# A change to a kernel

A Trainium2 kernel in raw Bass. Each change is traced through the code before it is run; then its result is given, and at the end why.

## The inputs

From the reference program:

~~~python
kernel_name = 'mk_metaformer_d4_conv_nhwc128_r4_e77193'
~~~

The reference program's inputs, by name, type and shape:

~~~text
x: float32 [2, 32, 32, 32]
L0_conv_in_proj_w: float32 [128, 32]
L0_conv_conv_w: float32 [64, 1, 3, 3]
L0_conv_conv_b: float32 [64]
L0_conv_x_proj_w: float32 [4, 40, 64]
L0_conv_dt_projs_w: float32 [4, 64, 8]
L0_conv_dt_projs_b: float32 [4, 64]
L0_conv_A_logs: float32 [256, 16]
L0_conv_Ds: float32 [256]
L0_conv_ln_w: float32 [64]
L0_conv_ln_b: float32 [64]
L0_conv_out_proj_w: float32 [32, 64]
L0_ffn_W: float32 [32, 32]
L0_ffn_V: float32 [32, 32]
L0_ffn_gamma: float32 [32]
L0_ffn_beta: float32 [32]
L1_conv_W: float32 [3, 3, 32, 32]
L1_conv_beta: float32 [3]
L1_conv_v: float32 [3]
L1_conv_bias: float32 [3]
L1_ffn_gate_w: float32 [16, 32]
L1_ffn_gate_b: float32 [16]
L1_ffn_weight1: float32 [16, 33, 128]
L1_ffn_weight2: float32 [16, 129, 32]
L2_conv_coefs: float32 [32, 32, 15]
L2_conv_bias: float32 [1, 1, 1, 32]
L2_conv_diag_bias: float32 [1, 1, 1, 32]
L2_ffn_W: float32 [32, 32]
L2_ffn_V: float32 [32, 32]
L2_ffn_gamma: float32 [32]
L2_ffn_beta: float32 [32]
L3_conv_Wq: float32 [32, 32]
L3_conv_Wk: float32 [32, 32]
L3_conv_Wv: float32 [32, 32]
L3_conv_pos1: float32 [1, 1, 2, 64, 64]
L3_conv_pos2: float32 [1, 1, 2, 16, 16]
L3_conv_pos3: float32 [1, 1, 2, 256, 256]
L3_conv_pos4: float32 [1, 1, 2, 4, 4]
L3_conv_Wo: float32 [32, 32]
L3_conv_bo: float32 [32]
L3_ffn_gate_w: float32 [16, 32]
L3_ffn_gate_b: float32 [16]
L3_ffn_weight1: float32 [16, 33, 128]
L3_ffn_weight2: float32 [16, 129, 32]
~~~

## The kernel

This version passes the check below. Parts that the changes do not touch are left out, as marked.

~~~python
import itertools
import numpy as np
import concourse.bass as bass
from concourse import mybir
from contextlib import ExitStack
F32 = mybir.dt.float32
BF16 = mybir.dt.bfloat16
I32 = mybir.dt.int32
ACT = mybir.ActivationFunctionType
ALU = mybir.AluOpType
AX_X = mybir.AxisListType.X
NB, SIDE, C = 2, 32, 32
T = SIDE * SIDE
R = NB * C
D = 64
NS = 16
WIN = 8
NW = (SIDE // WIN) ** 2
POS = WIN * WIN
L = NB * POS
RANK = 8
BANK = 512
E, HID, TOPK = 16, 128, 8
MARK = -3e38
NLEV = 5
# ... lines 26 to 43 left out
def build_program(nc, io):
    with ExitStack() as ctx:
        sig = Signals(nc, ctx)
        chain_n = {"dve": 0, "act": 0, "pool": 0}
        def sb(name, shape, dt=F32, stack=ctx):
            return stack.enter_context(nc.sbuf_tensor(name, shape, dt))
# ... lines 50 to 57 left out
        ident = sb("ident", [128, 128])
# ... lines 59 to 63 left out
        xn = xn_one[0:R]
        xn_tok = sb("xn_tok", [128, T // 128, R])
# ... lines 66 to 69 left out
        def keep_streaming(pe, dump, n):
            for _ in range(n):
                pe.matmul(dump, stream[:, 0:128], stream[:], start=True, stop=True)
# ... lines 73 to 141 left out
            def wait_out(self, eng, h=1):
                eng.wait_ge(sig["ln_out"], 2 * self.k + h + 1)
            def wait_tokens(self, eng):
                eng.wait_ge(sig["ln_scaled"], 2 * self.k + 2)
        with ExitStack() as st:
# ... lines 147 to 166 left out
            with ExitStack() as s2:
# ... lines 168 to 177 left out
                acc = sb("acc", [128, SIDE // 2, SIDE], stack=s2)
                pick_f = y_l[0:96, 0:2].rearrange("p k w d -> p (k w d)").rearrange("p (n m) -> p n m", n=NS)
                with ExitStack() as s3:
                    p_a = ps("p_a", [128, T], stack=s3)
# ... lines 182 to 185 left out
                    norm = Norm(p_a, p_b, eps6, x_tok)
# ... lines 187 to 191 left out
                    with nc.Block() as block:
                        @block.sync
                        def _(sp):
# ... lines 195 to 199 left out
                            for t, n in ((w_bc, "w_bc"), (xw, "xw"), (dtw, "dtw"), (b_dt, "b_dt"), (perm, "perm"),
                                         (skip, "skip"), (pick_f, "pick"), (w_out, "w_out"),
                                         (ln_w, "ln_w"), (ln_b, "ln_b"), (unperm, "unperm")):
                                sp.dma_start(t[:] if t is not pick_f else t, io[n]).then_inc(sig["load_scan"], 16)
                            sp.wait_ge(sig["load_scan"], 16 * 11)
# ... lines 205 to 219 left out
                        def _(pe):
# ... lines 221 to 232 left out
                            for h in range(2):
                                c = slice(h * BANK, (h + 1) * BANK)
                                norm.wait_out(pe, h)
                                pe.matmul(p_v[:, c], w_in[:, 0], xn[:, c], start=True, stop=True).then_inc(sig["xv"], 1)
# ... lines 237 to 247 left out
                        def _(dve):
# ... lines 249 to 258 left out
                            dve.scalar_tensor_tensor(acc[:], tap_rows(8, MID, MID), w_conv[:, 8:9], acc[:], ALU.mult, ALU.add).then_inc(sig["conv_lower"], 1)
# ... lines 260 to 288 left out
                with ExitStack() as s3:
                    p_t = ps("p_t", [L, NW * D], stack=s3)
                    p_w = ps("p_w", [128, 128], stack=s3)
                    p_s = ps("p_s", [128, 4, BANK], stack=s3)
                    NPAIR = NW // 2
                    with nc.Block() as block:
# ... lines 295 to 305 left out
                        def _(pe):
                            for w in range(NW):
                                for b in range(NB):
                                    rows = slice(b * D, (b + 1) * D)
# ... lines 310 to 331 left out
                        def _(dve):
# ... lines 333 to 336 left out
                            for back in range(2):
                                rows = slice(back * D, (back + 1) * D)
# ... lines 339 to 344 left out
                        def _(act):
                            act.activation(ln_one[:, 0:1], ln_one[:, 0:1], ACT.Ln, bias=1.0)
                            act.activation(ln_one[:, 1:2], ln_one[:, 1:2], ACT.Exp).then_inc(sig["ln_one"], 1)
                            for i in range(1, NPAIR, 2):
                                act.wait_ge(sig["seq_made"], i + 1)
                                copy_seq(i, act.copy).then_inc(sig["seq_copied_odd"], 1)
                with ExitStack() as s3:
# ... lines 352 to 362 left out
                    with nc.Block() as block:
# ... lines 364 to 377 left out
                        def _(act):
                            act.wait_ge(sig["ln_one"], 1)
                            for i in range(NCH):
                                k, c = cols(i)
                                act.wait_ge(sig["step_made"], i + 1)
                                act.activation(ex[:, k, c], p_d[:, i % 4], ACT.Abs, bias=b_dt[:, k:k + 1]).then_inc(sig["abs"], 1)
                                act.activation(above[:, k, c], p_d[:, i % 4], ACT.Relu, bias=b_dt[:, k:k + 1]).then_inc(sig["step_read"], 1)
                                act.wait_ge(sig["abs"], i + 1)
                                act.activation(ex[:, k, c], ex[:, k, c], ACT.Exp, scale=-1.0).then_inc(sig["exp_neg"], 1)
# ... lines 387 to 390 left out
                            for i in range(NCH):
                                k, c = cols(i)
                                act.activation(step[:, k, c], ex[:, k, c], ACT.Ln, bias=1.0).then_inc(sig["log1"], 1)
# ... lines 394 to 427 left out
                        def _(sp):
                            for i, s in enumerate(("part_hi", "part_mid", "part_lo")):
                                sp.wait_ge(sig[s], 4)
                                for k in range(2):
                                    for dst, row in ((b_parts, 0), (c_parts, 32)):
                                        sp.dma_start(dst[32 * i:32 * i + 32, k], part[i][k * R + row:k * R + row + 32]).then_inc(sig["parts_stacked"], 16)
                            sp.wait_ge(sig["parts_stacked"], 192)
            with ExitStack() as s2:
                UC = NW * L // 2
# ... lines 437 to 452 left out
                p_o = p_bb[:, 1]
# ... lines 454 to 473 left out
                with nc.Block() as block:
                    @block.tensor
                    def _(pe):
# ... lines 477 to 541 left out
                        for h in range(2):
                            pe.wait_ge(sig["y_normed"], h + 1)
                            for w in range(HW8 * h, HW8 * (h + 1)):
                                for b in range(NB):
                                    rows = slice(b * POS, (b + 1) * POS)
# ... lines 547 to 556 left out
                    def _(act):
                        def read_y(g):
                            act.wait_ge(sig["y_summed"], (g + 1) * NS)
                            act.copy(group_out(g, 0, HW8), group_in(0, HW8)).then_inc(sig["y_read"], 1)
                        def decays(u):
# ... lines 562 to 566 left out
                            src = step[:, k, c0:c0 + UC].rearrange("p (w l) -> p w l", l=L)
# ... lines 568 to 571 left out
                            act.activation(dst[:, :, 1:L], src[:, :, 1:L], ACT.Exp, scale=decay[:, k, n:n + 1]).then_inc(sig["d_a"], 1)
# ... lines 573 to 598 left out
                        def roots(h):
                            w = slice(HW8 * h, HW8 * (h + 1))
                            act.wait_ge(sig["y_sqsum"], h + 1)
                            act.activation(stat[:, 2, w], stat[:, 1, w], ACT.Sqrt, bias=eps5[:, 0:1], scale=1.0 / D).then_inc(sig["y_sd"], 1)
                        def scale_shift(h):
                            act.wait_ge(sig["y_turned"], h + 1)
                            for wy in (2 * h, 2 * h + 1):
                                src = p_img[:, 4 * wy * POS:(4 * wy + 4) * POS].rearrange("p (w y x) -> p y w x", w=4, y=WIN)
                                dst = y_img[:, WIN * wy:WIN * wy + WIN].rearrange("p y (w x) -> p y w x", w=4)
                                act.activation(dst, src, ACT.Identity, bias=ln_b[:, 0:1], scale=ln_w[:, 0:1]).then_inc(sig["y_scaled"], 1)
                        squares(0)
                        roots(0)
                        for i, w in enumerate((0, 4)):
                            act.wait_ge(sig["y_last"], i + 1)
                            act.copy(group_out(3, w, 4), group_in(w, 4)).then_inc(sig["y_last_read"], 1)
# ... lines 614 to 618 left out
                    def _(dve):
# ... lines 620 to 636 left out
                        half = lambda h: slice(HW8 * h, HW8 * (h + 1))
                        spread = lambda n, w: stat[:, n, w].rearrange("p (w a) -> p w a", a=1).broadcast_to([L, HW8, D])
                        def centre(h, src):
# ... lines 640 to 642 left out
                            dve.tensor_tensor(y_tok[:, w], src, spread(0, w), ALU.subtract).then_inc(sig["y_centred"], 1)
                        def normalise(h):
                            w = half(h)
                            dve.wait_ge(sig["y_squared"], h + 1)
                            dve.tensor_reduce(stat[:, 1, w], y_sq[:, w], AX_X, ALU.add).then_inc(sig["y_sqsum"], 1)
# ... lines 648 to 690 left out
def more(nc, io, loc):
    ctx, sig, sb, ps, chain, unchain, Norm = (loc[k] for k in ("ctx", "sig", "sb", "ps", "chain", "unchain", "Norm"))
    keep_streaming, stream = loc["keep_streaming"], loc["stream"]
    x, xn, ident, eps5, eps6, ones64, xn_tok = (loc[k] for k in ("x", "xn", "ident", "eps5", "eps6", "ones64", "xn_tok"))
    xn_one = loc["xn_one"]
    ln_sq = loc["ln_sq"]
    def halves():
        return [(h, slice(h * BANK, (h + 1) * BANK)) for h in range(2)]
    def recurrent(tag, swept, use, beside):
# ... lines 700 to 702 left out
        with ExitStack() as st:
# ... lines 704 to 711 left out
            with ExitStack() as s2:
                p_a = ps(tag + "p_a", [128, T], stack=s2)
# ... lines 714 to 717 left out
                norm = Norm(p_a, p_b, eps5)
                with nc.Block() as block:
                    @block.sync
                    def _(sp):
                        for t, src in ((w, io[tag + "_W"]), (v, io[tag + "_V"]), (gb, io[tag + "_gb"])):
                            sp.dma_start(t[:], src).then_inc(s("load"), 16)
                        beside.load(sp)
                        sp.wait_ge(*at("load", 48))
                    @block.tensor
                    def _(pe):
# ... lines 728 to 731 left out
                        norm.wait_out(pe, 1)
                        for h, c in halves():
                            for b in range(NB):
                                rows = slice(b * C, (b + 1) * C)
# ... lines 736 to 747 left out
                    def _(dve):
# ... lines 749 to 757 left out
                        dve.wait_ge(*at("sd", 1))
# ... lines 759 to 768 left out
                    def _(act):
                        norm.act(act)
                        act.wait_ge(*at("stats", 1))
                        act.activation(mv[hi, 4:5], mv[hi, 1:2], ACT.Sqrt, bias=eps5[hi, 0:1]).then_inc(s("sd"), 1)
# ... lines 773 to 780 left out
            with ExitStack() as s2:
                p_z = ps(tag + "p_z", [128, 2, BANK], stack=s2)
                if not swept:
# ... lines 784 to 787 left out
                    with nc.Block() as block:
                        @block.tensor
                        def _(pe):
# ... lines 791 to 806 left out
                            ns, columns = next(others)
                            for t in range(T):
# ... lines 809 to 814 left out
                                if t == BULK + 5:
                                    assert not columns
                                    others = itertools.chain(others, front.pe_bulk(pe))
                                    ns, columns = next(others, (0, 0))
                                if t > HALF + 4 and columns and goes(ns, columns):
                                    beats.append((ns, columns + 8))
                                    ns, columns = next(others, (0, 0))
                                    continue
                                if t > HALF + 4 and not columns:
                                    ns, columns = next(others, (0, 0))
# ... lines 825 to 845 left out
                else:
# ... lines 847 to 863 left out
                    with nc.Block() as block:
# ... lines 865 to 908 left out
                        def _(dve):
# ... lines 910 to 918 left out
                            dve.tensor_reduce(count[:], differ[:].rearrange("p n b -> p (n b)"), AX_X, ALU.max).then_inc(s("differ"), 1)
# ... lines 920 to 925 left out
            with nc.Block() as block:
# ... lines 927 to 935 left out
                def _(act):
                    act.activation(xn[C:R], by_batch[0:C, 1:T + 1, 1], ACT.Copy).then_inc(s("moved"), 1)
    with ExitStack() as st:
# ... lines 939 to 954 left out
        class Filter:
            def load(self, sp):
                sp.dma_start(wf[:], io["bin_w"]).then_inc(sig["load_bin"], 16)
                sp.dma_start(sc[:], io["bin_s"]).then_inc(sig["load_bin"], 16)
# ... lines 959 to 964 left out
            def dve_spread(self, dve, link, p):
                dve.wait_ge(sig["load_bin"], 32)
                dve.tensor_reduce(sm[:, 0:1], wf[:], AX_X, ALU.add).then_inc(sig["w_sum"], 1)
# ... lines 968 to 971 left out
            def act_root(self, act, p):
                act.wait_ge(sig["w_sqtotal"], 1)
                act.activation(sm[:, 3:4], p[0:R, T - 1:T], ACT.Sqrt, scale=1.0 / N_ALL).then_inc(sig["w_sd"], 1)
# ... lines 975 to 980 left out
            def dve_solve(self, dve, link, p):
# ... lines 982 to 997 left out
                for k in range(NLEV):
# ... lines 999 to 1001 left out
                    rows = row[:].rearrange("p (a b) -> p a b", a=1).broadcast_to([R, NLEV, NLEV + 1])
# ... lines 1003 to 1022 left out
        p_a = ps("b1p_a", [128, T], stack=st)
        p_b = ps("b1p_b", [128, T], stack=st)
        p_c = ps("b1p_c", [128, 2, BANK], stack=st)
        PART = BANK // 2
        norm = Norm(p_a, p_b, eps6)
# ... lines 1028 to 1030 left out
        with nc.Block() as block:
# ... lines 1032 to 1035 left out
            def _(pe):
                norm.pe(pe, 11)
                norm.wait_out(pe)
# ... lines 1039 to 1050 left out
            def _(act):
# ... lines 1052 to 1056 left out
                act.copy(further, inner).then_inc(sig["acts_further"], 1)
            @block.vector
            def _(dve):
                link = chain(dve, "dve")
                norm.dve(dve)
                norm.wait_out(dve)
                for n in range(NACT):
                    dve.tensor_scalar(sg[:, n], xn[:], shift(n), -0.5, ALU.add, ALU.add).then_inc(sig["act_in"], 1)
# ... lines 1065 to 1080 left out
    def experts(tag, use):
# ... lines 1082 to 1084 left out
        G = NB * E
        NTG = T // 128
        with ExitStack() as st:
# ... lines 1088 to 1106 left out
            p_a = ps(tag + "p_a", [128, T], stack=st)
# ... lines 1108 to 1110 left out
            norm = Norm(p_a, p_b, eps5)
            p_l = p_l2[0:G].rearrange("p h n -> p (h n)")
            p_m = p_a[0:G]
            p_pool, p_e, p_r = p_a[0:R, 0:G], p_b[0:C, BANK:BANK + G], p_a[0:G, BANK:BANK + C]
            p_x = [p_l2[h * R:(h + 1) * R, h] for h in range(2)]
            PER = NTG // 2
            with nc.Block() as block:
                @block.sync
                def _(sp):
                    for t, n in ((gate, tag + "_gate"), (w1, tag + "_w1"), (w2, tag + "_w2"), (b2, tag + "_b2"), (own, "own")):
                        sp.dma_start(t[:], io[n]).then_inc(s("load"), 16)
                    sp.dma_start(pooled[3 * C:], io["own_one"]).then_inc(s("load"), 16)
                    sp.wait_ge(*at("load", 96))
# ... lines 1124 to 1127 left out
                def _(pe):
# ... lines 1129 to 1131 left out
                    for h, c in halves():
                        norm.wait_out(pe, h)
# ... lines 1134 to 1160 left out
                    pe.transpose(p_r, outs[:].rearrange("p b e -> p (b e)"), ident[0:C, 0:C]).then_inc(s("out_turned"), 1)
# ... lines 1162 to 1172 left out
                def _(act):
# ... lines 1174 to 1177 left out
                    act.activation(pr[:], p_m, ACT.Exp, bias=small[:, 0:1], accum_out=small[:, 1:2]).then_inc(s("exp"), 1)
# ... lines 1179 to 1181 left out
                    take_pooled(1, act.copy)
# ... lines 1183 to 1185 left out
                def _(dve):
                    link = chain(dve, "dve")
                    norm.dve(dve)
                    for h, c in halves():
# ... lines 1190 to 1196 left out
                    pick_out(slice(0, BANK))
                    link(dve.reciprocal(small[:, 2:3], small[:, 1:2]))
                    dve.tensor_scalar(shares[:], ident[0:G, 0:G], small[:, 2:3], None, ALU.mult).then_inc(s("weights"), 1)
                    pick_out(slice(BANK, T)).then_inc(s("weights"), 1)
# ... lines 1201 to 1205 left out
                    take_pooled(0, dve.tensor_copy)
                    dve.wait_ge(*at("expert_out", 1))
                    dve.wait_ge(*at("load", 96))
                    dve.tensor_tensor(outs[:], p_e.rearrange("p (e b) -> p b e", b=NB),
                                      b2[:].rearrange("p (a e) -> p a e", a=1).broadcast_to([C, NB, E]), ALU.add).then_inc(s("biased"), 1)
                    dve.wait_ge(*at("out_turned", 1))
                    for b in range(NB):
                        ins = dve.tensor_scalar(outb[:, b], p_r, own[:, b:b + 1], small[:, 2:3], ALU.mult, ALU.mult)
                    ins.then_inc(s("outb"), 1)
                    for h, c in halves():
                        dve.wait_ge(*at("spread", h + 1))
# ... lines 1217 to 1301 stand in the diff
        HEADS = 2
        HC = C // 4 // HEADS
        JC = NB * HEADS * HC
        NJ = NB * HEADS
        KEYS = 256
        W1, W3 = (SIDE // 8) ** 2, (SIDE // 16) ** 2
        WITHIN = {2: 0, 0: 1}
        aq = sb("aq", [128, 2, 128], stack=st)
        ak = sb("ak", [128, 2, 128], stack=st)
        aqk = sb("aqk", [128, 2, 128], stack=st)
        E3C = NB * 3 * HEADS * HC
# ... lines 1313 to 1328 left out
        vv = sb("vv", [128, 2, NTG, NJ, 32], stack=st)
# ... lines 1330 to 1332 left out
        scored = sb("scored", [128, EARLY, NJ, KEYS], stack=st)
        weights = sb("weights", [128, EARLY, 2, BANK], stack=st)
        nmx = sb("anmx", [128, NU, NJ, 2], stack=st)
# ... lines 1336 to 1369 left out
        def entries(u):
            g, t = units[u]
            for j in range(NJ):
                for n in range(1 if g == 2 else 2):
                    c = slice(0, KEYS) if g == 2 else slice(n * 128, (n + 1) * 128)
                    bias = pos3[:, t % 2, j % 2] if g == 2 else pos1[:, j % 2]
                    yield j, n, c, bias
        def score(pe, dst, u, j, n=0):
            g, t = units[u]
            rows = slice(32 * j, 32 * j + 32)
# ... lines 1380 to 1384 left out
        def score_half(pe, dst, u, j, n):
            t = units[u][1]
            rows = slice(32 * j, 32 * j + 32)
            k0 = t // 2 * KEYS + n * 128
            return pe.matmul(dst[:, n * 128:(n + 1) * 128], q[rows, 0, t * 128:(t + 1) * 128], xo[rows, 0, k0:k0 + 128], start=True, stop=True)
        def biased(dve, banks, u):
            last = 0 if units[u][0] == 2 else 1
            for j, n, c, bias in entries(u):
                if n == 0:
                    dve.wait_ge(sig["at_scores"], NJ * u + j + 1)
                ins = dve.tensor_tensor_reduce(scored[:, u % EARLY, j, c], banks[j][:, c], bias, 1.0, 3e38, ALU.add, ALU.min, nmx[:, u, j, n:n + 1])
                if n == last:
                    ins.then_inc(sig["at_max"], 1)
        def shifted(dve, u):
            dve.wait_ge(sig["at_max"], NJ * (u + 1))
# ... lines 1400 to 1411 left out
        class Front:
            @staticmethod
            def load(sp):
                loads = [(aq, "at_q"), (ak, "at_k"), (av, "at_v"), (ae1, "at_e1"), (ae3, "at_e3"), (pos1, "pos1"), (pos2, "pos2"),
                         (pos3, "pos3"), (pos4, "pos4"), (abo, "at_bo"), (ao, "at_o"), (aow, "at_ow"), (centre, "centre"), (spread_var, "spread_var")]
                for t, n in loads:
                    sp.dma_start(t if n in ("at_v", "at_e3") else t[:], io[n]).then_inc(sig["load_at"], 16)
# ... lines 1419 to 1426 left out
            def add_states(self, eng, part):
# ... lines 1428 to 1430 left out
                eng.tensor_copy(xn[C:R, c], self.by_batch[0:C, states, 1]).then_inc(sig["part_added"], 1)
                eng.tensor_tensor(x[0:C, c], x[0:C, c], self.by_batch[0:C, states, 0], ALU.add).then_inc(sig["part_added"], 1)
                eng.wait_ge(sig["part_added"], 3 * part + 1)
                eng.tensor_tensor(x[C:R, c], x[C:R, c], xn[C:R, c], ALU.add).then_inc(sig["part_added"], 1)
# ... lines 1435 to 1455 left out
            def norm(self, dve, link, part):
# ... lines 1457 to 1459 left out
                turned = by_token(self.p_tok[:, a * R:b * R])
# ... lines 1461 to 1487 left out
            def centre_old(self, pe):
                pe.wait_ge(sig["weights_in"], 2 * EARLY)
                pe.matmul(self.p_tok[:, 0:128], centre[:, 0], x[:, T - 128:T], start=True, stop=False).then_inc(sig["last_centred"], 1)
# ... lines 1491 to 1497 left out
            def norm_last(self, dve, link):
# ... lines 1499 to 1505 left out
                for g in self.ORDER[2]:
                    side = 8 if g == 0 else 16
                    rows = lambda t: t.rearrange("p (y v x) -> p v y x", v=SIDE // side, x=side)
# ... lines 1509 to 1524 left out
            def copy_queries(self, dve, part, g, src):
                a, b = self.PARTS[part]
                for r, n, dst in strips(g, q[:, WITHIN[g]], 4 * a, 4 * (b - a)):
                    rows = src[:, r * SIDE:(r + n) * SIDE].rearrange("p (v y x) -> p v y x", y=n, x=8 if g == 0 else 16)
# ... lines 1529 to 1547 left out
            def score_early(self, pe, u):
                for n in range(2):
# ... lines 1550 to 1553 left out
                    if n == 0 and 0 < u < FIRST:
                        pe.wait_ge(sig["at_max"], NJ * u)
# ... lines 1556 to 1646 left out
            def pe_bulk(self, pe):
# ... lines 1648 to 1653 left out
                pe.wait_ge(sig["at_max"], NJ * FIRST)
# ... lines 1655 to 1709 left out
            def rest(self, p_z):
                p_tok, p_back, p_q, p_e = self.p_tok, self.p_back, self.p_q, self.p_e
                p_t, p_o = p_z, p_e[:, 1]
# ... lines 1713 to 1715 left out
                RUNS = ((2, 0, 0, 8), (0, 0, 8, 12), (0, 1, 12, 16), (2, 1, 16, 24))
# ... lines 1717 to 1728 left out
                with nc.Block() as block:
                    @block.tensor
                    def _(pe):
# ... lines 1732 to 1761 left out
                        def turn_run(i):
                            pe.wait_ge(sig["at_raw"], i + 1)
                            free(f"o{i}")
                            for t in range(4):
                                last = pe.transpose(ring(f"o{i}")[:, t * 128:(t + 1) * 128], raw[:, i % 2, t * 128:(t + 1) * 128], ident[:])
                            last.then_inc(sig["ring_made"], 1)
                        def turn_run_back(i):
                            was_read(pe, f"o{i}")
                            free(f"b{i}")
                            for t in range(4):
                                last = pe.transpose(ring(f"b{i}")[0:32, t * 128:(t + 1) * 128], o_norm[:, i % 2, t], ident[:])
                            last.then_inc(sig["ring_made"], 1)
                        def mix_run(i):
                            g, half, _, _ = RUNS[i]
                            was_read(pe, f"b{i}")
                            pe.matmul(p_x[half], aow[:, WITHIN[g]], og[:, i % 2], start=(i in (0, 2)), stop=(i == 3)).then_inc(sig["at_mixed"], 1)
                        def late_scores(u):
                            for j, n in [(j, n) for j in range(NJ) for n in range(1 if units[u][0] == 2 else 2)]:
                                if n == 0 and u > EARLY:
                                    pe.wait_ge(sig["at_max"], NJ * (u - 1) + j + 1)
# ... lines 1782 to 1784 left out
                        def turn_across(name, n):
                            pe.wait_ge(sig["cross_normed"], 2 - n)
                            free(name)
                            pe.transpose(ring(name)[:, 0:128], o_tok[:, n], ident[:]).then_inc(sig["ring_made"], 1)
                        def mix_across1(half):
                            was_read(pe, "x1")
                            for w in range(8 * half, 8 * half + 8):
                                pixels = p_x[w // 8].rearrange("p (u y v x) -> p u v y x", y=8, x=8, v=4)
                                for b in range(NB):
                                    pe.matmul(pixels[b * C:(b + 1) * C, w // 4 % 2, w % 4], ao[:, 1, w * C:(w + 1) * C], o_chan[:, 1, b * 64:(b + 1) * 64],
                                              start=False, stop=False)
                        def mix_across3():
                            was_read(pe, "x3")
                            for t in range(NTG):
                                dst = p_x[t % 4 // 2].rearrange("p (y v x) -> p v y x", y=16, x=16, v=2)[:, t % 2, 8 * (t // 4):8 * (t // 4) + 8]
# ... lines 1800 to 1807 stand in the diff
                        for k, g in enumerate((0, 2)):
                            for _ in self.project(pe, 2, g, p_q[:, k], 4 + k + 1):
                                pass
                        self.last_across(pe, *self.half_pieces())
                        pe.wait_ge(sig["qk_read"], 7)
                        late_scores(7)
                        values(6)
                        values(7)
                        self.last_values(pe, p_v)
                        values(8)
                        values(9)
# ... lines 1819 to 1837 left out
                        values(17)
                        late_scores(10)
                        turn(18)
                        turn(19)
                        mix_run(1)
                        values(18)
                        values(19)
                        turn_run(2)
                        late_scores(11)
                        turn(20)
                        turn(21)
# ... lines 1849 to 1861 stand in the diff
                        mix_across1(1)
                        mix_across3()
                        mix_run(3)
                    @block.vector
                    def _(dve):
                        link = chain(dve, "dve")
                        def summed(dst, prod, nth):
                            dve.wait_ge(sig["at_prod"], nth)
                            link(dve.tensor_reduce(dst, prod, AX_X, ALU.add))
                        def scores(dst, stat, pos_, lead):
                            rows, keys = dst.shape[1], dst.shape[2]
                            folded = dst.rearrange("p r k -> p (r k)").rearrange("p (a m) -> p a m", a=lead)
                            bias = pos_.rearrange("p (a m) -> p a m", a=1).broadcast_to([128, lead, pos_.shape[1]])
                            link(dve.scalar_tensor_tensor(folded, folded, HC_SCALE, bias, ALU.mult, ALU.add))
                            link(dve.tensor_reduce(stat, dst, AX_X, ALU.max))
                            dve.tensor_tensor(dst, dst, stat.rearrange("p (r a) -> p r a", a=1).broadcast_to([128, rows, keys]),
                                              ALU.subtract).then_inc(sig["across_shifted"], 1)
                        def scores1(h):
                            n = W1 * W1
                            rows = slice(h * W1, (h + 1) * W1)
                            summed(sc1[:, rows].rearrange("p r k -> p (r k)"), prod1[:, h].rearrange("p (m c) -> p m c", c=HC), h + 1)
                            scores(sc1[:, rows], st1[:, 0, rows], pos2[:, h * n:(h + 1) * n], 1)
# ... lines 1884 to 1886 left out
                        def sums(src, stat, nth):
                            dve.wait_ge(sig["at_exp_across"], nth)
                            link(dve.tensor_reduce(stat[:, 1], src, AX_X, ALU.add))
                            link(dve.reciprocal(stat[:, 2], stat[:, 1]))
                        def finish1(h):
                            n = W1 * HC
                            rows = slice(h * W1, (h + 1) * W1)
                            sums(sc1[:, rows], st1[:, :, rows], h + 1)
                            outs = prod1[:, h, 0:n]
                            summed(outs, pv1[:, h].rearrange("p (m j) -> p m j", j=W1), 4 + h)
                            over_ = st1[:, 2, rows].rearrange("p (w a) -> p w a", a=1)
# ... lines 1898 to 1911 left out
                        def divide(i):
# ... lines 1913 to 1915 left out
                            src = ring(f"o{i}").rearrange("p (t j c) -> p t j c", t=4, c=32)
                            over = rden[:, i % 2].rearrange("p (t j a) -> p t j a", t=4, a=1)
                            link(dve.reciprocal(over, src[:, :, :, HC:HC + 1]))
                            dve.tensor_tensor(o_norm[:, i % 2, :, 0:16].rearrange("p t (j c) -> p t j c", c=HC), src[:, :, :, 0:HC],
                                              over.broadcast_to([128, 4, NJ, HC]), ALU.mult).then_inc(read_sem(f"o{i}"), 1)
# ... lines 1921 to 1949 left out
                    def _(act):
                        def early_exponentials(u):
                            act.activation(weights[:, u], weights[:, u], ACT.Exp, scale=-1.0).then_inc(sig["at_exp"], 1)
                        def exponentials(u):
                            for j, n, c, _ in entries(u):
                                act.wait_ge(sig["at_max"], NJ * u + j + 1)
# ... lines 1956 to 1958 left out
                        def late_weights(s):
# ... lines 1960 to 1962 left out
                            if u in BY_ACT:
                                act.copy(weights[:, u % EARLY, n], ring(f"s{s}")).then_inc(read_sem(f"s{s}"), 1)
                            else:
                                act.activation(weights[:, u % EARLY, n], ring(f"s{s}"), ACT.Exp, scale=-1.0).then_inc(read_sem(f"s{s}"), 1)
                        def raw_copy(i):
# ... lines 1968 to 1970 left out
                            act.copy(raw[:, i % 2], p_o).then_inc(sig["at_raw"], 1)
                        def copy_run(i):
                            g, half, _, _ = RUNS[i]
# ... lines 1974 to 1977 left out
                            src = ring(f"b{i}")[0:32].rearrange("p (u v y x) -> p u v y x", v=SIDE // side, y=side, x=side)
# ... lines 1979 to 1985 left out
                        def copy_across_out(name, n):
                            made(act, name)
                            act.copy(o_chan[:, n], ring(name)[:, 0:128]).then_inc(read_sem(name), 1)
# ... lines 1989 to 2049 left out
    with ExitStack() as st:
        o_tok = sb("o_tok", [128, T // 128, NB, C], stack=st)
        p_o = ps("fp_o", [128, T // 128 * R], stack=st)
        with nc.Block() as block:
# ... lines 2054 to 2059 left out
            def _(dve):
                dve.wait_ge(sig["out_turned"], 1)
                dve.tensor_copy(o_tok[:].rearrange("p j b c -> p (j b c)"), p_o[:]).then_inc(sig["out_tok"], 1)
            @block.sync
            def _(sp):
                sp.wait_ge(sig["out_tok"], 1)
                for b in range(NB):
                    sp.dma_start(io["out"][b].rearrange("(j p) c -> p j c", p=128), o_tok[:, :, b, :]).then_inc(sig["stored"], 16)
                sp.wait_ge(sig["stored"], 32)
def scan_orders():
# ... lines 2070 to 2081 left out
    along = np.argsort(np.array([curve(WIN, i, j) for j in range(WIN) for i in range(WIN)]))
    rows = [(b, int(q)) for q in along for b in range(NB)]
# ... lines 2084 to 2123 left out
    return np.concatenate([v, v], axis=0)
# ... lines 2125 to 2130 left out
def pack(i):
# ... lines 2132 to 2139 left out
    w_bc = np.zeros((2, D, 2, 2, 2, NS), np.float32)
# ... lines 2141 to 2144 left out
    a["w_bc"] = w_bc.reshape(2 * D, 2, 4 * NS)
    a["xw"] = xp[:, :RANK].transpose(1, 0, 2)
    a["dtw"] = i[p + "dt_projs_w"].transpose(2, 0, 1)
    a["b_dt"] = i[p + "dt_projs_b"].reshape(2, 2, D).transpose(0, 2, 1).reshape(128, 2)
    a["a_log"] = i[p + "A_logs"].reshape(2, 2, D, NS).transpose(0, 2, 1, 3).reshape(128, 2, NS)
    a["skip"] = np.broadcast_to(i[p + "Ds"].reshape(1, 4, D), (L, 4, D))
    a["w_out"] = two(i[p + "out_proj_w"].T)
    a["ln_w"] = twice(i[p + "ln_w"].reshape(D, 1))
    a["ln_b"] = twice(i[p + "ln_b"].reshape(D, 1))
    for l in ("L0", "L2"):
        a[l + "_W"] = twice(i[l + "_ffn_W"].T)
        v = np.zeros((2 * C, 128), np.float32)
        v[:C, :C] = i[l + "_ffn_V"].T
        v[C:, :C] = np.eye(C, dtype=np.float32)
        a[l + "_V"] = v
        gb = np.zeros((2 * C, 2), np.float32)
        gb[C:, 0] = i[l + "_ffn_gamma"]
        gb[C:, 1] = i[l + "_ffn_beta"]
        a[l + "_gb"] = gb
    a["bin_w"] = twice(i["L1_conv_W"].transpose(2, 0, 1, 3).reshape(C, 9 * C))
    a["bin_s"] = column(np.concatenate([i["L1_conv_beta"], i["L1_conv_v"], i["L1_conv_bias"]]), R)
    for l in ("L1", "L3"):
        a[l + "_gate"] = np.concatenate([two(i[l + "_ffn_gate_w"].T), np.tile(i[l + "_ffn_gate_b"].reshape(1, E), (1, NB))])
        w = i[l + "_ffn_weight1"]
        o = np.zeros((3 * C + 3, 6, HID), np.float32)
        for e in range(E):
            o[e % 3 * C:(e % 3 + 1) * C, e // 3] = w[e, :C]
            o[3 * C + e % 3, e // 3] = w[e, C]
        a[l + "_w1"] = o
        a[l + "_w2"] = i[l + "_ffn_weight2"][:, :HID].transpose(1, 0, 2)
# ... lines 2175 to 2180 stand in the diff
    ok = np.zeros((2, 2, 32, 2, 2, 2, C), np.float32)
    for b in range(2):
        oq[b, :, :4, :, b, 0] = w["q"][:, [2, 0]].transpose(2, 3, 1, 0)
        for h in range(2):
            ok[b, h, :4, :, b, h] = w["k"][:, [2, 0], h].transpose(2, 1, 0)
    a["at_q"] = oq.reshape(128, 2, 128)
    a["at_k"] = ok.reshape(128, 2, 128)
    o = np.zeros((2, C, 2, 2, 8), np.float32)
    e1 = np.zeros((2, C, 2, 3, 8), np.float32)
    for b in range(2):
        o[b, :, :, b] = w["v"][:, [2, 0]].reshape(C, 2, 8)
        for t, n in enumerate("qkv"):
            e1[b, :, b, t] = w[n][:, 1].reshape(C, 8)
    a["at_v"] = every_other(o.reshape(2 * C, 2, 16))
    a["at_e1"] = every_other(e1.reshape(2 * C, 2, 24))
    e3 = np.zeros((2, C, 2, 3, 8), np.float32)
    for b in range(2):
        for t, n in enumerate("qkv"):
            e3[b, :, b, t] = w[n][:, 3].reshape(C, 8)
    a["at_e3"] = every_other(e3.reshape(2 * C, 48))
    wo = i["L3_conv_Wo"].reshape(4, 8, C)
    o = np.zeros((2, 128, 512), np.float32)
# ... lines 2203 to 2208 left out
    o = np.zeros((32, 2, 2, C), np.float32)
    for b in range(2):
        for n, g in enumerate((2, 0)):
            o[b * 8:(b + 1) * 8, n, b] = wo[g]
    a["at_ow"] = o.reshape(32, 2, 2 * C)
    a["at_bo"] = twice(i["L3_conv_bo"].reshape(C, 1))
    pos = i["L3_conv_pos1"].reshape(2, 64, 64)
    o = np.full((128, 2, 128), MASKED, np.float32)
# ... lines 2217 to 2223 left out
def kernel(**inputs):
# ... lines 2225 to 2228 left out
    io = {n: nc.dram_tensor(f"in_{n}", a.shape, mybir.dt.from_np(a.dtype), kind="ExternalInput").ap()
          for n, a in arrays.items()}
    io["out"] = nc.dram_tensor("out_x", (NB, T, C), F32, kind="ExternalOutput").ap()
# ... lines 2232 to 2234 left out
~~~

## The check

Each version is built for the chip and then run in the instruction-level simulator with its race detector on. The run must end, and the outputs must be finite and agree with the reference within bounds. A version can fail by a data race, a semaphore race, a deadlock, NaN or inf, wrong values, a read of memory that it has not written, or a refusal by the build. The simulator fills memory that was never written with NaN and refuses most reads of bytes that still belong to an earlier tile.

## Change 1, to the kernel above

~~~diff
--- before.py
+++ after.py
@@ -1217,85 +1217,95 @@
                         dve.tensor_tensor(x[:, c], x[:, c], p_x[h], ALU.add)
                     unchain(link, "dve")
     experts("L1", 0)
+    NSUM = 3 * SIDE + 2
     with ExitStack() as st:
         ew = sb("ew", [R, NBASIS, R], stack=st)
         eb = sb("eb", [R, 2], stack=st)
-        sr = sb("sr", [R, SIDE], stack=st)
-        scl = sb("scl", [R, SIDE], stack=st)
-        dg = sb("dg", [R, SIDE], stack=st)
-        tot = sb("tot", [R, 2], stack=st)
+        esum = sb("esum", [128, T // 128, NSUM], stack=st)
+        sums = sb("sums", [R, NSUM], stack=st)
+        sr, scl, dg = (sums[:, k * SIDE:(k + 1) * SIDE] for k in range(3))
+        sd, sa = (sums[:, 3 * SIDE + k:3 * SIDE + k + 1].broadcast_to([R, SIDE]) for k in range(2))
         rc = sb("rc", [R, 3, SIDE], stack=st)
-        acc = sb("eacc", [R, SIDE, SIDE], stack=st)
-        low = sb("elow", [R, SIDE, SIDE], stack=st)
+        positive = sb("epos", [R, T], stack=st)
+        SLOPE = 0.01
         p_a = ps("e2p_a", [128, T], stack=st)
         p_b = ps("e2p_b", [128, T], stack=st)
         p_c = ps("e2p_c", [128, 2, BANK], stack=st)
         p_r = ps("e2p_r", [128, 2, BANK], stack=st)
+        p_s = p_a[0:R, 0:NSUM]
         norm = Norm(p_a, p_b, eps6)
-        xi = xn[:].rearrange("p (i j) -> p i j", j=SIDE)
         with nc.Block() as block:
             @block.sync
             def _(sp):
                 sp.dma_start(ew[:], io["eq_w"]).then_inc(sig["load_eq"], 16)
                 sp.dma_start(eb[:], io["eq_b"]).then_inc(sig["load_eq"], 16)
-                sp.wait_ge(sig["load_eq"], 32)
+                sp.dma_start(esum[:], io["eq_sum"]).then_inc(sig["load_eq"], 16)
+                sp.wait_ge(sig["load_eq"], 48)
             @block.tensor
             def _(pe):
                 norm.pe(pe, 6)
-                pe.wait_ge(sig["load_eq"], 32)
-                norm.wait_out(pe)
+                pe.wait_ge(sig["load_eq"], 48)
+                for j in range(T // 128):
+                    last = pe.matmul(p_s, xn_tok[:, j], esum[:, j], start=(j == 0), stop=(j == T // 128 - 1))
+                last.then_inc(sig["eq_sums"], 1)
                 turned = xn[:].rearrange("p (i j) -> p j i", j=SIDE)
                 half = lambda h: (p_c[h * R:(h + 1) * R, h], 16 * h)
+                norm.wait_out(pe)
                 for h, c in halves():
                     pe.matmul(half(h)[0], ew[:, 9], xn[:, c], start=True, stop=False)
+                pe.wait_ge(sig["eq_sums"], 2)
+                bias = lambda k: eb[:, k:k + 1].broadcast_to([R, SIDE])
+                along = [(ew[:, 8], sr), (ew[:, 7], scl), (ew[:, 11], dg), (ew[:, 13], sd), (ew[:, 14], sa), (ident[0:R, 0:R], bias(0))]
+                diagonal = [(ew[:, 2], sr), (ew[:, 3], scl), (ew[:, 0], dg), (ew[:, 1], sd), (ew[:, 4], sa), (ident[0:R, 0:R], bias(1))]
+                down = [(ew[:, 5], scl), (ew[:, 6], sr), (ew[:, 12], dg)]
+                for n in range(6):
+                    for rows, terms in ((slice(0, R), along), (slice(R, 2 * R), diagonal)):
+                        k, what = terms[n]
+                        pe.matmul(p_r[rows, 0, 0:SIDE], k, what, start=(n == 0), stop=(n == 5))
+                for n, (k, what) in enumerate(down):
+                    last = pe.matmul(p_r[0:R, 0, SIDE:2 * SIDE], k, what, start=(n == 0), stop=(n == 2))
+                last.then_inc(sig["eq_lines"], 1)
                 for h in range(2):
-                    last = pe.matmul(half(h)[0], ew[:, 10], turned[:, 16 * h:16 * h + 16], start=False, stop=True)
+                    pe.matmul(half(h)[0], ew[:, 10], turned[:, 16 * h:16 * h + 16], start=False, stop=False)
+                keep_streaming(pe, norm.dump, 2)
+                pe.wait_ge(sig["eq_lines"], 3)
+                rows_of = lambda h: rc[:, 0, 16 * h:16 * h + 16].rearrange("p (i a) -> p i a", a=1).broadcast_to([R, 16, SIDE])
+                columns = rc[:, 1].rearrange("p (a j) -> p a j", a=1).broadcast_to([R, 16, SIDE])
+                for h in range(2):
+                    pe.matmul(half(h)[0][:, 16 * h:16 * h + 15 * (SIDE + 1) + 1:SIDE + 1], ident[0:R, 0:R], rc[:, 2, 16 * h:16 * h + 16], start=False, stop=False)
+                for h in range(2):
+                    pe.matmul(half(h)[0], ident[0:R, 0:R], rows_of(h), start=False, stop=False)
+                for h in range(2):
+                    last = pe.matmul(half(h)[0], ident[0:R, 0:R], columns, start=False, stop=True)
                 last.then_inc(sig["eq_full"], 1)
-                pe.wait_ge(sig["eq_sums"], 1)
-                sd = tot[:, 0:1].broadcast_to([R, SIDE])
-                sa = tot[:, 1:2].broadcast_to([R, SIDE])
-                along = [(8, sr[:]), (7, scl[:]), (11, dg[:]), (13, sd), (14, sa)]
-                down = [(5, scl[:]), (6, sr[:]), (12, dg[:])]
-                diagonal = [(2, sr[:]), (3, scl[:]), (0, dg[:]), (1, sd), (4, sa)]
-                for n in range(5):
-                    for rows, terms in ((slice(0, R), along), (slice(R, 2 * R), diagonal)):
-                        k, src = terms[n]
-                        last = pe.matmul(p_r[rows, 0, 0:SIDE], ew[:, k], src, start=(n == 0), stop=(n == 4))
-                last.then_inc(sig["eq_lines"], 1)
-                for n, (k, src) in enumerate(down):
-                    last = pe.matmul(p_r[0:R, 1, 0:SIDE], ew[:, k], src, start=(n == 0), stop=(n == 2))
-                last.then_inc(sig["eq_lines"], 1)
-                keep_streaming(pe, norm.dump, 17)
+                keep_streaming(pe, norm.dump, 12)
             @block.scalar
             def _(act):
                 norm.act(act)
+                act.wait_ge(sig["eq_lines"], 1)
+                act.copy(rc[:, 2], p_r[R:2 * R, 0, 0:SIDE]).then_inc(sig["eq_lines"], 1)
+                halved = lambda h: (slice(h * BANK, (h + 1) * BANK), p_c[h * R:(h + 1) * R, h])
+                act.wait_ge(sig["eq_full"], 1)
+                for h in (1, 0):
+                    c, out = halved(h)
+                    if h == 0:
+                        act.wait_ge(sig["eq_sums"], 3)
+                    act.activation(positive[:, c], out, ACT.Relu, scale=1.0 - SLOPE).then_inc(sig["eq_full"], 1)
             @block.vector
             def _(dve):
                 link = chain(dve, "dve")
                 norm.dve(dve)
-                norm.wait_out(dve)
-                dve.tensor_reduce(scl[:], xn[:].rearrange("p (i j) -> p j i", j=SIDE), AX_X, ALU.add)
-                link(dve.tensor_reduce(sr[:], xi, AX_X, ALU.add))
-                link(dve.tensor_copy(dg[:], xn[:, 0:T:SIDE + 1]))
-                link(dve.tensor_reduce(tot[:, 0:1], dg[:], AX_X, ALU.add))
-                dve.tensor_reduce(tot[:, 1:2], sr[:], AX_X, ALU.add).then_inc(sig["eq_sums"], 1)
+                dve.wait_ge(sig["eq_sums"], 1)
+                dve.tensor_copy(sums[:], p_s).then_inc(sig["eq_sums"], 1)
                 dve.wait_ge(sig["eq_lines"], 1)
-                dve.wait_ge(sig["load_eq"], 32)
-                link(dve.tensor_scalar(rc[:, 0], p_r[0:R, 0, 0:SIDE], eb[:, 0:1], None, ALU.add))
-                dve.wait_ge(sig["eq_full"], 1)
-                along = rc[:, 0].rearrange("p (i a) -> p i a", a=1).broadcast_to([R, SIDE, SIDE])
-                down = rc[:, 1].rearrange("p (a j) -> p a j", a=1).broadcast_to([R, SIDE, SIDE])
-                for h in range(2):
-                    i = slice(16 * h, 16 * h + 16)
-                    dve.tensor_tensor(acc[:, i], p_c[h * R:(h + 1) * R, h].rearrange("p (i j) -> p i j", j=SIDE), along[:, i], ALU.add)
-                link(dve.tensor_scalar(rc[:, 2], p_r[R:2 * R, 0, 0:SIDE], eb[:, 1:2], None, ALU.add))
-                dve.wait_ge(sig["eq_lines"], 2)
-                link(dve.tensor_copy(rc[:, 1], p_r[0:R, 1, 0:SIDE]))
-                link(dve.tensor_tensor(acc[:], acc[:], down, ALU.add))
-                diag = acc[:].rearrange("p i j -> p (i j)")[:, 0:T:SIDE + 1]
-                link(dve.tensor_tensor(diag, diag, rc[:, 2], ALU.add))
-                link(dve.scalar_tensor_tensor(low[:], acc[:], 0.01, acc[:], ALU.mult, ALU.max))
-                dve.tensor_tensor(x[:], x[:], low[:].rearrange("p i j -> p (i j)"), ALU.add)
+                dve.tensor_copy(rc[:, 0:2].rearrange("p k j -> p (k j)"), p_r[0:R, 0, 0:2 * SIDE]).then_inc(sig["eq_lines"], 1)
+                for h, c in halves():
+                    dve.wait_ge(sig["eq_full"], 1 + h)
+                    dve.scalar_tensor_tensor(x[:, c], p_c[h * R:(h + 1) * R, h], SLOPE, x[:, c], ALU.mult, ALU.add).then_inc(sig["eq_sums"], 1)
+                for h, c in reversed(halves()):
+                    dve.wait_ge(sig["eq_sums"], 3 + h)
+                    dve.wait_ge(sig["eq_full"], 3 - h)
+                    dve.tensor_tensor(x[:, c], x[:, c], positive[:, c], ALU.add)
                 unchain(link, "dve")
     with ExitStack() as st:
         NTG = T // 128
@@ -1800,8 +1810,9 @@
                                 last = pe.matmul(dst, ao[:, 0, t * R:(t + 1) * R], o_chan[:, 0], start=False, stop=(t == 5))
                             last.then_inc(sig["at_mixed"], 1)
                         self.centre_new(pe)
+                        keep_streaming(pe, p_o, 4)
                         self.sum_squares(pe)
-                        keep_streaming(pe, p_o, 1)
+                        keep_streaming(pe, p_o, 2)
                         for s in range(6):
                             values(s)
                             keep_streaming(pe, p_q[:, 1], 2)
@@ -1849,13 +1860,18 @@
                         turn_run_back(2)
                         values(20)
                         values(21)
+                        pe.wait_ge(sig["at_max"], NJ * 12)
+                        keep_streaming(pe, self.p_tok[:], 5)
                         mix_run(2)
                         turn(22)
                         turn(23)
+                        keep_streaming(pe, self.p_tok[:], 2)
                         values(22)
                         values(23)
+                        keep_streaming(pe, self.p_tok[:], 2)
                         turn_across("x1", 1)
                         turn_run(3)
+                        keep_streaming(pe, self.p_tok[:], 1)
                         mix_across1(0)
                         turn_across("x3", 0)
                         turn_run_back(3)
@@ -2175,6 +2191,11 @@
         a[l + "_b2"] = i[l + "_ffn_weight2"][:, HID].T
     cf = i["L2_conv_coefs"]
     a["eq_w"] = two(cf.transpose(0, 2, 1))
+    i_of, j_of = np.divmod(np.arange(T).reshape(T // 128, 128).T, SIDE)
+    line = np.arange(SIDE)
+    on = (i_of == j_of)[:, :, None]
+    a["eq_sum"] = np.concatenate([i_of[:, :, None] == line, j_of[:, :, None] == line, on & (i_of[:, :, None] == line),
+                                  on, np.ones((128, T // 128, 1), bool)], axis=2).astype(np.float32)
     a["eq_b"] = twice(np.stack([i["L2_conv_bias"].reshape(C), i["L2_conv_diag_bias"].reshape(C)], axis=1))
     w = {n: i["L3_conv_W" + n].reshape(C, 4, 2, 4) for n in "qkv"}
     oq = np.zeros((2, 2, 32, 2, 2, 2, C), np.float32)
~~~

### Trace

1. The hunks in order.
 - Equivariant stage, buffers: removes `sr`, `scl`, `dg`, `tot`, `acc`, `low` as tensors. Adds `esum` [128, 8, 98], `sums` [64, 98] with views `sr, scl, dg, sd, sa`, `positive` [64, 1024], and `p_s = p_a[0:R, 0:98]`.
 - sync: a third load; `load_eq` now goes to 48.
 - tensor: sums by matmul into `p_s`; lines into `p_r` bank 0 only; diagonal, rows and columns accumulated into `p_c`; `eq_sums`, `eq_lines`, `eq_full` renumbered.
 - scalar: a copy of the diagonal line and two Relu passes. vector: two copies, two multiply-adds, two adds; `norm.wait_out(dve)` goes.
 - Attention `rest`: 4 streaming matmuls into `p_o` before `sum_squares`, 2 after it instead of 1. Later a wait `at_max >= NJ * 12` and streaming of 5, 2, 2 and 1 into `self.p_tok`.
 - `pack`: adds `a["eq_sum"]`.

2. Contents of `eq_sum`. `np.arange(T).reshape(8, 128).T` is [128, 8], entry (p, j) = 128j + p; divmod by 32 gives i and j of the pixel. The widths are 32 + 32 + 32 + 1 + 1 = 98 = 3·32 + 2. Column block 0 sums over j for fixed i, the old `sr`. Block 1 is the old `scl`, block 2 picks pixel (i, i), column 96 is the diagonal total, column 97 the full total. This matches `sd` and `sa`. The dtype becomes float32, and the DMA shape [128, 8, 98] matches `esum`.

3. The sums matmul: `pe.matmul(p_s, xn_tok[:, j], esum[:, j], start=(j == 0), stop=(j == T // 128 - 1))`. At j=0, K=128, M=64, N=98 opens the group; j=3 adds; j=7 stops it. The output takes 392 bytes of one bank. Is `xn_tok` written by then? Norm's body is left out. `wait_tokens` names `ln_scaled` at 2k+2 as token completion, and the channel-major `xn` comes out of the same norm after `norm.pe`. That PE work would need the tokens, so the suspicion is not supported, though the deciding wait is left out. The same wait would cover the last read of `p_a`.

4. The read of `p_s`. The vector engine waits for `eq_sums >= 1`, which only the last sums matmul can give, then copies and raises it to 2. Does the tensor engine touch that bank meanwhile? Its next matmuls go to `p_c`, then it stops at `pe.wait_ge(sig["eq_sums"], 2)`. Streaming into `norm.dump` comes later, so wherever the dump lies it cannot hit this read.

5. The lines. `along` and `diagonal` have six terms: n=0 starts, n=5 stops. They use partitions 0–63 and 64–127 of `p_r` bank 0. Does one start spoil the other? The Trainium skill's PSUM page gives the zero region as bank × written quadrants, so quadrants 0–1 and 2–3 are independent. `down` then starts in quadrants 0–1 at columns 32–63. It clears bits but not data, and the `along` group has already stopped, so columns 0–31 keep their sums. The bias terms multiply the identity by `eb` broadcast, which gives the same additions as the removed scalar adds. `eb` and `ew` have landed at `load_eq` 48 = 3 × 16.

6. Readers of the lines. Both engines wait for `eq_lines >= 1`. ACT reads partitions 64–127 of bank 0; the vector engine reads 0–63, columns 0–63, of the same bank. Is this a bank conflict? The PSUM page says collisions are per bank × quadrant, with different quadrants of one bank measured clean. The two reads share no quadrant. The tensor engine meanwhile writes only `p_c` and the dump. Their two increments take the count from 1 to 3, and `pe.wait_ge(sig["eq_lines"], 3)` needs both in either order. `rc[:, 0:2]` and `rc[:, 2]` are then complete.

7. Accumulation into `p_c`. Half h is partitions 64h.. of bank h. The diagonal slice for h=0 is 0:496:33, 16 elements. For h=1 it is 16:512:33, with last element 511, inside the bank. Pixel (16h+r, 16h+r) lies at 32r + 16h + r, which matches for r = 0, 7, 15. `rows_of(h)` has value `rc[:, 0, i]` across 32 columns, and `columns` repeats `rc[:, 1]` over 16 rows; both stream 512 elements. Every bit was set by the `ew[:, 9]` matmul, so all later ones add. The final write of half 1 raises `eq_full` to 1. Matmuls complete in program order, so half 0 is finished too.

8. The tail, by counts. ACT at `eq_full` 1 reads half 1 (bank 1) and gives 2. The vector engine at 1 reads half 0 (bank 0), giving `eq_sums` 3, then needs `eq_full` 2 before bank 1, giving `eq_sums` 4. ACT needs `eq_sums` 3 before bank 0, giving `eq_full` 3. The banks are swapped only after both handovers. Is there a cycle? Neither first pass waits for the other, so no.

9. Final adds: h=1 waits `eq_sums` 4 and `eq_full` 2, so `positive` half 1 and its own `x` write are complete. h=0 waits 3 and 3; both hold. `reversed(halves())` works because `halves` returns a list. The formula is 0.01·y + relu(0.99·y): y for y ≥ 0, 0.01·y below, the old result. The multiply-add has one PSUM input and one SBUF input, which is legal.

10. Removed `norm.wait_out(dve)`. The vector engine no longer reads `xn`; its first `x` write follows `eq_full` 1, and the tensor engine passed `norm.wait_out(pe)` before that. `link` is unused between `chain` and `unchain`; their bodies are left out, and nothing printed makes a zero count wrong. `sums`, `esum` and `positive` together are smaller than the removed `acc` and `low`.

11. Attention, `p_o` streaming. `p_o = p_e[:, 1]`. At the earlier place only `centre_new` has been issued in this block. The old code already streamed into the bank right after `sum_squares`, before `values(0)`. Could someone still read `p_e[:, 1]`, with `sum_squares` holding back the old stream? That body is left out; no printed line shows such a reader.

12. Attention, `p_tok` streaming. It is one bank wide by `self.p_tok[:, a * R:b * R]`, with at most 8 · 64 = 512 columns. The new wait is 4 · 12 = 48. `biased` gives four increments for each unit, and the last unit scored is 11, so 48 is reached exactly. Can it deadlock? It stands after `late_scores(11)`, and the next `turn(22)` needs unit 11's weights, hence the same maxima. Only `mix_run(2)` moves behind it, and its mixed bank is still being accumulated up to `mix_run(3)`. No cycle appears.

13. Does `p_tok` hold live data then, as a ring slot or `p_x`? Lines 1713–1715 and 1717–1728, where `p_x` and the ring are laid out, are left out. The wait fits a bank whose last readers are the score maxima. Later streams at `values(22)` and `mix_across1(0)` rest on the same layout. This stays open, with no printed line making it a fault.

14. Weighing. The equivariant stage closes on counts, banks and arithmetic. Its riskiest new access is the crossed ACT and vector reading of `p_c`, closed by `act.wait_ge(sig["eq_sums"], 3)` and `dve.wait_ge(sig["eq_full"], 1 + h)`. The remaining risk is the dump bank in attention, guarded by `pe.wait_ge(sig["at_max"], NJ * 12)`. The forecast is a pass.

Verdict before the run: it passes the check (chance of passing: 77 in 100).

### Result

The version passed the check. It also gave the right result on a Trainium2 chip.

## Why change 1 passed

A near version failed with a data race:

~~~text
PsumBankConflict: PSUM bank conflict (core 0): Activation READ(e2p_c) and the earlier DVE READ(e2p_c) both use PSUM bank 4, partitions 0-31, and nothing orders them: the earlier instruction is DVE instruction #385 and engine Activation is only synchronized with DVE instructions through #384.
[cut]
~~~

From that version to this one:

~~~diff
--- before.py
+++ after.py
@@ -1285,7 +1285,11 @@
                 act.wait_ge(sig["eq_lines"], 1)
                 act.copy(rc[:, 2], p_r[R:2 * R, 0, 0:SIDE]).then_inc(sig["eq_lines"], 1)
-                for h, c in halves():
-                    act.wait_ge(sig["eq_full"], 1)
-                    act.activation(positive[:, c], p_c[h * R:(h + 1) * R, h], ACT.Relu, scale=1.0 - SLOPE).then_inc(sig["eq_full"], 1)
+                halved = lambda h: (slice(h * BANK, (h + 1) * BANK), p_c[h * R:(h + 1) * R, h])
+                act.wait_ge(sig["eq_full"], 1)
+                for h in (1, 0):
+                    c, out = halved(h)
+                    if h == 0:
+                        act.wait_ge(sig["eq_sums"], 3)
+                    act.activation(positive[:, c], out, ACT.Relu, scale=1.0 - SLOPE).then_inc(sig["eq_full"], 1)
             @block.vector
             def _(dve):
@@ -1297,8 +1301,9 @@
                 dve.tensor_copy(rc[:, 0:2].rearrange("p k j -> p (k j)"), p_r[0:R, 0, 0:2 * SIDE]).then_inc(sig["eq_lines"], 1)
                 for h, c in halves():
-                    dve.wait_ge(sig["eq_full"], 1)
-                    link(dve.scalar_tensor_tensor(x[:, c], p_c[h * R:(h + 1) * R, h], SLOPE, x[:, c], ALU.mult, ALU.add))
-                for h, c in halves():
-                    dve.wait_ge(sig["eq_full"], 2 + h)
+                    dve.wait_ge(sig["eq_full"], 1 + h)
+                    dve.scalar_tensor_tensor(x[:, c], p_c[h * R:(h + 1) * R, h], SLOPE, x[:, c], ALU.mult, ALU.add).then_inc(sig["eq_sums"], 1)
+                for h, c in reversed(halves()):
+                    dve.wait_ge(sig["eq_sums"], 3 + h)
+                    dve.wait_ge(sig["eq_full"], 3 - h)
                     dve.tensor_tensor(x[:, c], x[:, c], positive[:, c], ALU.add)
                 unchain(link, "dve")
~~~

The easiest place to break was the tail of the equivariant stage, where ACT and DVE both read `p_c` after the same event, `eq_full` 1. The PSUM page counts two reads by different engines in one bank × quadrant as a collision, and the message enforces the same.

The passing version crosses the halves. ACT runs `for h in (1, 0)`, so it reads half 1 (bank 1 of `p_c`, partitions 64–127) while DVE reads half 0 (bank 0, partitions 0–63). ACT enters half 0 only after `act.wait_ge(sig["eq_sums"], 3)`, which DVE's first multiply-add supplies. DVE enters half 1 only after `eq_full` 2 from `dve.wait_ge(sig["eq_full"], 1 + h)`, which ACT's first Relu supplies.

The near version had both engines walk `halves()` from half 0 behind `eq_full` 1. Its message names PSUM bank 4, partitions 0-31. `p_a` and `p_b` take two banks each, so bank 4 is likely the first bank of `e2p_c`, and DVE #385 is likely the half-0 multiply-add. ACT was synchronized only through #384. DVE's half 1 also waited only for `eq_full` 1, so the same conflict was open there (not run).

The trace in hindsight. The forecast was right. Step 8 decided it: the counts `eq_sums` 3 and `eq_full` 2 recount correctly, and both handovers stand in the code. The bank reasoning of steps 5 and 6, the slice stops 496 and 512 (last element 511) in step 7, and the formula in step 9 also hold. Step 10's space claim holds too: 3136 + 392 + 4096 = 7624 bytes against 8192.

Step 3 (tokens ready), step 11 (only `centre_new` issued earlier), step 12 (unit 11 is last, `turn(22)` needs its weights) and step 13 (`p_tok` layout) rested on left-out lines or inference. The pass settles those doubts for the simulator, and the chip run gave the right result, though neither shows the hidden waits.

To carry over. When a change lets ScalarE and VectorE both read one matmul result in PSUM, list bank and quadrant for each pass of each engine, and wherever both visit the same pair, reads included, require something that orders the two, such as a semaphore handover.
